# A change to a kernel

A Trainium2 kernel in raw Bass. Each change is traced through the code before it is run; then its result is given, and at the end why.

## The inputs

From the reference program:

~~~python
kernel_name = 'mk_adaln_d2_jaxref_r8_d8c63c'
~~~

The reference program's inputs, by name, type and shape:

~~~text
L0_attn_x: float32 [16, 256, 128]
L0_attn_Wattn: float32 [128, 384]
L0_attn_battn: float32 [384]
L0_attn_Wproj: float32 [128, 128]
L0_attn_bproj: float32 [128]
L0_attn_embk: float32 [128, 8]
L0_attn_embv: float32 [128, 8]
L0_ffn_gate_w: float32 [128, 8]
L0_ffn_c_fc: float32 [8, 128, 512]
L0_ffn_fc_bias: float32 [8, 1, 512]
L0_ffn_c_proj: float32 [8, 512, 128]
L0_ffn_proj_bias: float32 [8, 1, 128]
L0_c: float32 [16, 128]
L0_wmod: float32 [128, 768]
L1_attn_wq: float32 [128, 128]
L1_attn_bq: float32 [128]
L1_attn_wk: float32 [128, 128]
L1_attn_bk: float32 [128]
L1_attn_wv: float32 [128, 128]
L1_attn_bv: float32 [128]
L1_attn_wo: float32 [128, 128]
L1_attn_bo: float32 [128]
L1_attn_wi1: float32 [64, 128]
L1_attn_bi1: float32 [64]
L1_attn_wi2: float32 [1, 64]
L1_attn_bi2: float32 [1]
L1_ffn_Wr: float32 [128, 8]
L1_ffn_br: float32 [8]
L1_ffn_Wi: float32 [8, 128, 512]
L1_ffn_bi: float32 [8, 512]
L1_ffn_Wg: float32 [8, 128, 512]
L1_ffn_bg: float32 [8, 512]
L1_ffn_Wo: float32 [8, 512, 128]
L1_ffn_bo: float32 [8, 128]
L1_ffn_gamma: float32 [8, 128]
L1_ffn_beta: float32 [8, 128]
L1_c: float32 [16, 128]
L1_wmod: float32 [128, 768]
~~~

## The kernel

This version passes the check below. Parts that the changes do not touch are left out, as marked.

~~~python
from contextlib import ExitStack
import concourse.bass as bass
from concourse import mybir
ALU = mybir.AluOpType
ACT = mybir.ActivationFunctionType
AX = mybir.AxisListType
F32 = mybir.dt.float32
I32 = mybir.dt.int32
U32 = mybir.dt.uint32
BF16 = mybir.dt.bfloat16
P = 128
B, T, C, H = 16, 256, 128, 16
HD = C // H
NTOK = B * T
NT = NTOK // P
CH = 512
NCH = NTOK // CH
# ... lines 18 to 25 left out
E = 8
def view(ap, offset, dims):
    return bass.AP(ap.tensor, ap.offset + offset, [list(ap.ap[0])] + dims)
def wait(eng, sem, value):
    if isinstance(value, int) and value <= 0:
        return
    eng.wait_ge(sem, value)
def phase_semaphore(nc, k, name):
# ... lines 34 to 48 left out
def norm_phase(nc, k, name, layer, beside, r, counted):
    with ExitStack() as ctx:
        def sb(n, s, dt=F32):
            return ctx.enter_context(nc.sbuf_tensor(n + name, s, dt))
        def sem(n):
            return phase_semaphore(nc, k, n + name)
# ... lines 55 to 63 left out
        block = ctx.enter_context(nc.Block())
# ... lines 65 to 76 left out
        def _(pe):
            def turn_back(c):
                wait_normed(pe, c)
                wait(pe, h_ready, c - 1)
                for j in range(4):
                    m = pe.transpose(ps_out[:, c % 2, j * P:(j + 1) * P], normed[:, c % 3, j * P:(j + 1) * P], k.ident[:, :])
                m.then_inc(back, 1)
            def rows(c):
                pe.wait_ge(h_ready, c + 1)
                if c == 0:
                    pe.wait_ge(ident_copied, 2)
                for u in (2 * c, 2 * c + 1):
                    wait(pe, r.rows_act if (u - 3) % 2 == 0 else r.rows_dve, (u - 3) // 2 + 1)
                    for t in (2 * u, 2 * u + 1):
                        m = pe.matmul(ps_rows[:, u % 3, t % 2 * (C + E):(t % 2 + 1) * (C + E)], k.hT[:, t * P:(t + 1) * P],
                                      ident_w[:, :], start=True, stop=True)
                    m.then_inc(rows_turned, 1)
            for n in range(NCH + 1):
                if chunk(n):
                    turn_back(n)
                if chunk(n - 1):
                    rows(n - 1)
# ... lines 99 to 193 left out
def spread(sp, a, b, paced=None):
# ... lines 195 to 211 left out
def open_phase(nc, d, k, a):
    with ExitStack() as ctx:
        def sb(n, s, dt=F32):
            return ctx.enter_context(nc.sbuf_tensor(n, s, dt))
        def sem(n):
            return phase_semaphore(nc, k, n)
# ... lines 218 to 239 left out
        x_in = [sem(f"x_in{i}") for i in range(NCH)]
# ... lines 241 to 253 left out
        a.q_out = [sem(f"q_out{n}") for n in range(NCH)]
        block = ctx.enter_context(nc.Block())
        EARLY = 4
        @block.sync
        def _(sp):
# ... lines 259 to 271 left out
            sp.dma_start(bv[:, :], bass.AP(d["L0_attn_battn"].tensor, 2 * C, [[0, P], [1, C]])).then_inc(w_in, 16)
# ... lines 273 to 278 left out
            sp.dma_start(a.ev_line[0:NREL, :], bass.AP(emb_v.tensor, (NREL - 1) * HD, [[0, NREL], [1, HD]])).then_inc(line_out, 16)
            sp.dma_start(a.ev_line[2 * NREL:3 * NREL, :], bass.AP(emb_v.tensor, 0, [[0, NREL], [1, HD]])).then_inc(line_out, 16)
# ... lines 281 to 284 left out
            for l, name in enumerate(("L0_attn_bproj", "L1_attn_bo")):
                sp.dma_start(proj_bias[:, l, :], bass.AP(d[name].tensor, 0, [[0, B], [1, C]])).then_inc(bias_in, 16)
# ... lines 287 to 298 left out
            sp.dma_start(a.ev[:, :], bass.AP(a.ev_line.tensor, 0, [[HD, P], [1, T * HD]])).then_inc(table_in, 16)
# ... lines 300 to 306 left out
        def _(pool):
# ... lines 308 to 362 left out
            for n in range(EARLY, NCH):
# ... lines 364 to 377 left out
        def _(pe):
# ... lines 379 to 421 left out
            for i in range(3, NCH + 2):
                if i == 5:
                    modulation(1)
                if i <= NCH:
# ... lines 426 to 428 left out
        def _(act):
# ... lines 430 to 467 left out
            for i in range(2, NCH + 3):
                if i < NCH:
# ... lines 470 to 474 left out
                if i <= NCH:
                    modulate(i - 1)
        @block.vector
        def _(dve):
# ... lines 479 to 542 left out
            for i in range(2, NCH + 3):
                if i < NCH:
# ... lines 545 to 555 left out
def rel_attention_phase(nc, k, a):
    with ExitStack() as ctx:
        def sb(n, s, dt=F32):
            return ctx.enter_context(nc.sbuf_tensor(n, s, dt))
        def sem(n):
            return phase_semaphore(nc, k, n)
# ... lines 562 to 570 left out
        gates, wproj = sb("gates0", [P, 2, 2, C]), sb("wproj_b0", [P, 2, C])
# ... lines 572 to 580 left out
        inv_copied, y_ready, projd, added = (sem(n) for n in ("inv_copied", "y_ready", "projd", "added"))
        wproj_ready, x_biased, stats_ready = (sem(n) for n in ("wproj_ready", "x_biased", "stats_ready_x"))
        gates_in = [sem(f"gates_in0{i}") for i in range(2)]
        summed, inv_ready, inv_spread, inv_turned = (sem(n) for n in ("summed", "inv_ready", "inv_spread", "inv_turned"))
        folded = sem("folded")
        block = ctx.enter_context(nc.Block())
        PAIRS = NP * B
        STEPS = PAIRS + NP + 1
        def exists(m):
            return 0 <= m < PAIRS
# ... lines 591 to 618 left out
        def _(sp):
            def gate_rows(b):
                wait(sp, wproj_ready, b - 1)
                wait(sp, x_biased, b - 1)
                sp.dma_start(gates[:, b % 2, :, :], bass.AP(k.gate_dram.tensor, 6 * C * b, [[0, P], [1, 2 * C]])).then_inc(gates_in[b % 2], 16)
            spread(sp, a, 1)
            sp.wait_ge(a.gates_out, 32)
            for b in range(2, B):
                if b % 2 == 0:
                    sp.wait_ge(a.q_out[b // 2], 16)
                sp.wait_ge(a.rel_ready, b - 1)
                gate_rows(b - 2)
                spread(sp, a, b, score)
            gate_rows(B - 2)
            gate_rows(B - 1)
        @block.gpsimd
        def _(pool):
# ... lines 636 to 648 left out
            def gate_weights(b):
                pool.wait_ge(gates_in[b % 2], 16 * (b // 2 + 1))
                wait(pool, projd, b - 1)
                pool.tensor_tensor(wproj[:, b % 2, :], a.wproj[:, :], gates[:, b % 2, 0, :], ALU.mult).then_inc(wproj_ready, 1)
                xs = k.x[:, 2 * b:2 * b + 2, :]
                pool.tensor_tensor(xs, xs, view(gates[:, b % 2, 1, :], 0, [[0, 2], [1, C]]), ALU.add).then_inc(x_biased, 1)
# ... lines 655 to 662 left out
            for m in range(STEPS):
# ... lines 664 to 672 left out
                elif j == 1:
                    if b + 1 < B:
                        rel(pool, a, b + 1)
                elif j == 2:
# ... lines 677 to 681 left out
        def _(pe):
# ... lines 683 to 759 left out
            def project(b):
                pe.wait_ge(y_ready, b + 1)
# ... lines 762 to 766 left out
            for m in range(STEPS):
# ... lines 768 to 780 left out
                elif j == 1:
# ... lines 782 to 787 left out
                elif j == 2:
# ... lines 789 to 809 left out
        def _(dve):
# ... lines 811 to 825 left out
            def normalize(b):
# ... lines 827 to 830 left out
                dve.tensor_tensor(y_T[:, b % 2, :], ps_y[:, 0, :], inv_y[:, :], ALU.mult).then_inc(y_ready, 1)
# ... lines 832 to 897 left out
def sparse_loads(sp, d, a):
# ... lines 899 to 906 left out
    sp.dma_start(a.bi2[:, :], bass.AP(d["L1_attn_bi2"].tensor, 0, [[0, P], [1, 1]]),
                 allow_slow_non_contiguous=True).then_inc(a.w_in, 16)
    for i, name in enumerate(("bk", "bv")):
        sp.dma_start(a.bkv[:, i * C:(i + 1) * C],
                     bass.AP(d["L1_attn_" + name].tensor, 0, [[0, P], [1, C]])).then_inc(a.w_in, 16)
    sp.wait_ge(a.w_in, 16 * 11)
TINY = 2.0 ** -126
def middle_phase(nc, k, r, a):
    with ExitStack() as ctx:
        def sb(n, s, dt=F32):
            return ctx.enter_context(nc.sbuf_tensor(n, s, dt))
        def sem(n):
            return phase_semaphore(nc, k, n)
# ... lines 920 to 922 left out
        before = sb("before", [P, 2, T])
        got, rows_in = r.got, r.rows_in
        both = sb("both", [P, 2, 4, C])
        stats = sb("stats1", [P, 4, 6])
        moments = k.moments
        std, rstd, shift = sb("std1", [P, NT]), sb("rstd1", [P, NT]), sb("shift1", [P, NT])
# ... lines 929 to 932 left out
        imp_col = sb("imp_col", [P, NT])
# ... lines 934 to 940 left out
        part_ready, both_ready, gated, added = sem("part_ready"), sem("both_ready"), sem("gated_m"), sem("added0")
        gates, gates_in = r.gates, r.gates_in
        stats_ready, var_ready, std_ready = sem("stats_ready_m"), sem("var_ready_m"), sem("std_ready_m")
        rstd_ready, shift_ready, norm_done = sem("rstd_ready_m"), sem("shift_ready_m"), sem("norm_done_m")
        back, h_ready, const_ready = sem("back_m"), sem("h_ready_m"), sem("const_ready_m")
        w_turned, w_copied, wi2_ready, pool_step = sem("w_turned1"), sem("w_copied1"), sem("wi2_ready"), sem("pool_step_m")
        q_ready, kv_ready, hid_ready, imp_ready = sem("q_ready1"), sem("kv_ready1"), sem("hid_ready1"), sem("imp_ready1")
        q_copied, kv_copied, hid_copied, imp_copied = sem("q_copied1"), sem("kv_copied1"), sem("hid_copied1"), sem("imp_copied1")
        col_turned, col_ready, ranked, bq_ready = sem("col_turned"), sem("col_ready"), sem("ranked"), sem("bq_ready")
        block = ctx.enter_context(nc.Block())
# ... lines 951 to 970 stand in the diff
            step(pool.memset(a.head_mask[:, :], 1.0))
            for p in range(4):
                m = a.head_mask[4 * HD * p:4 * HD * (p + 1), :]
                step(pool.affine_select(out=m, in_=m, compare_op=ALU.is_ge, fill=0.0, base=0,
                                        pattern=[[-HD, 4]], channel_multiplier=1))
                step(pool.affine_select(out=m, in_=m, compare_op=ALU.is_ge, fill=0.0, base=HD - 1,
# ... lines 977 to 984 stand in the diff
                pe.wait_ge(norm_done, n + 1)
                wait(pe, h_ready, n)
                for j in range(4):
                    m = pe.transpose(ps_out[:, j * P:(j + 1) * P], normed[:, n % 2, j * P:(j + 1) * P], k.ident[:, :])
# ... lines 989 to 1026 left out
                if chunk(i - 3):
                    keys_values(i - 3, 0)
                    importance(i - 3)
                if chunk(i - 3):
                    keys_values(i - 3, 1)
# ... lines 1032 to 1038 stand in the diff
                    act.activation(part[:, n % 2, j, :], got[:, 0, t, :], ACT.Copy, scale=r.weight[:, t:t + 1]).then_inc(part_ready, 1)
            def deviation(n):
                act.wait_ge(var_ready, n + 1)
                act.activation(std[:, 4 * n:4 * n + 4], moments[:, 4 * n:4 * n + 4, 1], ACT.Sqrt,
                               bias=k.eps[:, 0:1]).then_inc(std_ready, 1)
# ... lines 1044 to 1085 left out
                if chunk(i - 3):
                    importance(i - 3)
                if chunk(i - 1):
                    deviation(i - 1)
                    normalize(i - 1)
# ... lines 1091 to 1096 stand in the diff
                dve.wait_ge(added, n + 1)
                wait(dve, var_ready, n)
                dve.nop(nofuse=True)
                for j in range(4):
# ... lines 1101 to 1107 left out
            def weigh(n):
                wait(dve, added, n - 1)
                dve.wait_ge(part_ready, 4 * (n + 1))
                for j in range(4):
                    t = 4 * n + j
                    dve.scalar_tensor_tensor(out=both[:, n % 2, j, :], in0=got[:, 1, t, :], scalar=r.weight[:, NT + t:NT + t + 1],
                                             in1=part[:, n % 2, j, :], op0=ALU.mult, op1=ALU.add).then_inc(both_ready, 1)
# ... lines 1115 to 1126 left out
            def rank(n):
                dve.wait_ge(col_turned, n + 1)
                if n == 0:
                    dve.wait_ge(const_ready, 1)
# ... lines 1131 to 1171 left out
def sparse_attention_phase(nc, k, a):
    with ExitStack() as ctx:
        def sb(n, s, dt=F32):
            return ctx.enter_context(nc.sbuf_tensor(n, s, dt))
        def sem(n):
            return phase_semaphore(nc, k, n)
# ... lines 1178 to 1189 left out
        gates, wo = sb("gates1", [P, B, 2, C]), sb("wo_b1", [P, 2, C])
# ... lines 1191 to 1197 left out
        y_done, inv_copied, y_ready, projd = (sem(n) for n in ("y_done1", "inv_copied1", "y_ready1", "projd1"))
        added, biased = sem("added1"), sem("biased1")
        gates_in, wo_ready = sem("gates_in1"), sem("wo_ready1")
# ... lines 1201 to 1204 left out
        block = ctx.enter_context(nc.Block())
        k_at, v_at, out_at = 0, P, 2 * P
        ROUNDS = 2 * B
        def exists(m):
            return 0 <= m < ROUNDS
# ... lines 1210 to 1212 left out
        def _(sp):
            sp.dma_start(gates[:, :, :, :].rearrange("p b i c -> p b (i c)"),
                         bass.AP(k.gate_dram.tensor, 3 * C, [[0, P], [6 * C, B], [1, 2 * C]])).then_inc(gates_in, 16)
            sp.wait_ge(values_clear, 1)
            for b in range(B):
                sp.wait_ge(v_ready, b + 1)
                wait(sp, y_ready, b - 2)
                for h, r, n, c, at in pieces:
                    sp.dma_start(view(v_flat[at:at + n, b % 3, c, :, :], HD * h, [[4 * HD, 4], [1, HD]]),
                                 view(v_rows[r:r + n, b % 2, :], HD * h, [[4 * HD, 4], [1, HD]])).then_inc(v_in[b % 2], 16)
        @block.tensor
        def _(pe):
# ... lines 1225 to 1253 left out
            def values(b, parts):
                pe.wait_ge(copied, 2 * CHUNKS * (b + 1))
                pe.wait_ge(v_in[b % 2], 16 * len(pieces) * (b // 2 + 1))
                wait(pe, y_ready, b)
# ... lines 1258 to 1266 left out
            def project(b):
                pe.wait_ge(y_ready, b + 1)
# ... lines 1269 to 1294 left out
        def _(dve):
# ... lines 1296 to 1310 left out
            def normalize(b):
                dve.wait_ge(inv_copied, b + 1)
                dve.tensor_tensor(y_T[:, b % 2, :], ps_y[:, 0, :], inv_y[:, :], ALU.mult).then_inc(y_ready, 1)
# ... lines 1314 to 1369 left out
        def _(pool):
# ... lines 1371 to 1395 left out
            def gate_weights(b):
                wait(pool, projd, b - 1)
                if b == 0:
                    pool.wait_ge(gates_in, 16)
                pool.tensor_tensor(wo[:, b % 2, :], a.wo_T[:, :], gates[:, b, 0, :], ALU.mult).then_inc(wo_ready, 1)
                xs = k.x[:, 2 * b:2 * b + 2, :]
                pool.tensor_tensor(xs, xs, view(gates[:, b, 1, :], 0, [[0, 2], [1, C]]), ALU.add).then_inc(biased, 1)
# ... lines 1403 to 1420 left out
TOPK = 2
FF = 4 * C
FK = FF // P
CAPACITY = int(1.25 * NTOK * TOPK / E)
XS = 2 * P
MAXH = NTOK // P
SC = NTOK * TOPK // P + E - 1
PAIR_TILES = (SC - E) // 2
XTILES = PAIR_TILES + SC - 2 * PAIR_TILES
def halves(j):
    return 2 if j < PAIR_TILES else 1
def first_half(j):
    return 2 * min(j, PAIR_TILES) + max(j - PAIR_TILES, 0)
KT = TOPK * NT
def route_tables(nc, k, r, name, gate_w, gate_b, weights):
    r.w_in, r.const_ready, pool_step = (phase_semaphore(nc, k, n + name) for n in ("w_in", "const_ready", "pool_step"))
# ... lines 1437 to 1439 left out
    def beside(block):
        @block.sync
        def _(sp):
            sp.dma_start(r.w[:, :], gate_w).then_inc(r.w_in, 16)
            if gate_b is not None:
                sp.dma_start(r.bias[:, :], bass.AP(gate_b.tensor, 0, [[0, P], [1, E]])).then_inc(r.w_in, 16)
            for f, (_, b) in enumerate(weights.fc):
                for g in range(FK):
                    sp.dma_start(r.fc_biases[:, :, f, g], b[:, g * P:(g + 1) * P].rearrange("e p -> p e"),
                                 allow_slow_non_contiguous=True).then_inc(r.tables_in, 16)
            for i, t in enumerate(weights.rows):
                sp.dma_start(r.out_rows[:, i, :, :], bass.AP(t.tensor, 0, [[0, P], [1, E * C]])).then_inc(r.tables_in, 16)
            for n in range(NCH):
                sp.wait_ge(r.rows_act, n + 1)
                sp.wait_ge(r.rows_dve, n + 1)
                sp.dma_start(k.h_dram.rearrange("(n p) c -> p n c", p=P)[:, 4 * n:4 * n + 4, :],
                             r.rows[:, 4 * n:4 * n + 4, 0:C]).then_inc(r.h_stored, 16)
        @block.gpsimd
        def _(pool):
            step = Chain(pool, pool_step)
            def count(out, pattern, base=0, channel_multiplier=0):
                step(pool.iota(out, pattern, base=base, channel_multiplier=channel_multiplier,
                               allow_small_or_imprecise_dtypes=True))
            step(pool.memset(r.later[:, :], 0.0))
            step(pool.affine_select(out=r.later[:, :], in_=r.later[:, :], compare_op=ALU.is_gt, fill=-1.0, base=0,
                                    pattern=[[1, P]], channel_multiplier=-1))
            count(r.prio[:, :], [[-1, E]], base=E)
            count(r.steps[:, :, :], [[0, E], [P, MAXH]])
            count(r.lane[:, :], [[1, P]])
            count(r.column[:, :], [[1, SC]])
            count(r.choice_id[:, :], [[P, KT]], base=1, channel_multiplier=1)
            count(r.slot_id[:, :], [[P, SC]], base=TOPK * NTOK + 1, channel_multiplier=1)
            count(r.tile_no[:, 0:PAIR_TILES, :], [[2, PAIR_TILES], [0, E]])
            count(r.tile_no[:, PAIR_TILES:XTILES, :], [[1, XTILES - PAIR_TILES], [0, E]], base=2 * PAIR_TILES)
            pool.sem_inc(r.const_ready, 1)
    return beside
GROUP = 8
def route_phase(nc, k, r, name, biased, capacity, weights):
    with ExitStack() as ctx:
        def sb(n, s, dt=F32):
            return ctx.enter_context(nc.sbuf_tensor(n + name, s, dt))
        def sem(n):
            return phase_semaphore(nc, k, n + name)
        logit = r.rows[:, :, C:C + E]
        hit = sb("hit", [P, TOPK, NT, E])
        eq = sb("eq", [P, NT, E])
        top = sb("top", [P, TOPK, NT])
        best = sb("best", [P, NT])
        gap = sb("gap", [P, NT])
        upto = sb("upto", [P, KT, E])
        rank = sb("rank_e", [P, KT, E])
        ranked = sb("ranked_e", [P, KT, E])
        keep = sb("keep", [P, KT])
        need = sb("need", [P, E])
        pairs_i, odd_i = sb("pairs_i", [P, E], I32), sb("odd_i", [P, E], I32)
        pairs, odd = sb("pairs", [P, E]), sb("odd", [P, E])
        past, past_odd = sb("past", [P, E]), sb("past_odd", [P, E])
        bound, top_half = sb("bound", [P, E]), sb("top_half", [P, 1])
        start, last = sb("start", [P, E]), sb("last", [P, E])
        late = sb("late", [P, KT, E])
        past_all = sb("past_all", [P, XTILES])
# ... lines 1501 to 1507 stand in the diff
        column_hit = sb("column_hit", [P, 2 * GROUP, SC])
        owner_T = sb("owner_T", [SC, P])
        owner = sb("owner", [P, SC])
        token_f, second, free = sb("token_f", [P, SC]), sb("second", [P, SC]), sb("free", [P, SC])
# ... lines 1512 to 1519 left out
        block = ctx.enter_context(nc.Block())
        @block.sync
        def _(sp):
            if r.resident:
                for e in range(E):
                    for f, (w, _) in enumerate(weights.fc):
                        sp.dma_start(r.fc[:, e, f, :], w[e, :, :]).then_inc(r.weights_in, 16)
                    sp.dma_start(r.proj[:, e, :, :], weights.proj[e, :, :].rearrange("(f p) c -> p f c", p=P)).then_inc(r.weights_in, 16)
            sp.wait_ge(r.h_stored, 16 * NCH)
        @block.tensor
        def _(pe):
            pe.wait_ge(r.const_ready, 1)
            pe.wait_ge(hit_ready, 1)
            h = hit[:, :, :, :].rearrange("p c t e -> p (c t e)")
            pe.matmul(ps[:, 0, :], later[:, :], h, start=True, stop=False)
            pe.wait_ge(upto_ready, 1)
            pe.matmul(ps[:, 1, 0:E], k.ones[:, :], upto[:, KT - 1, :], start=True, stop=True).then_inc(total_ready, 1)
            pe.matmul(ps[:, 0, :], k.ones[:, :], upto[:, :, :].rearrange("p n e -> p (n e)"), start=False, stop=True).then_inc(rank_ready, 1)
            for n in range(KT):
                if n % GROUP == 0:
                    pe.wait_ge(lane_ready, n // GROUP + 1)
                pe.wait_ge(column_ready, n + 1)
                pe.matmul(ps[0:SC, 2, 0:P], column_hit[:, n % (2 * GROUP), :], lane_hit[:, n // GROUP % 2, n % GROUP, :],
                          start=n == 0, stop=n == KT - 1).then_inc(placed, 1)
            pe.wait_ge(owner_copied, 1)
            pe.transpose(ps[:, 0, 0:SC], owner_T[:, :], k.ident[0:SC, 0:SC]).then_inc(owner_turned, 1)
        @block.scalar
        def _(act):
            act.wait_ge(gap_ready, 1)
            act.activation(gap[:, :], gap[:, :], ACT.Exp).then_inc(exp_ready, 1)
            for n in range(KT):
                if n % GROUP == 0:
                    act.wait_ge(eq_ready, n // GROUP + 1)
                wait(act, placed, n - 2 * GROUP + 1)
                act.activation(column_hit[:, n % (2 * GROUP), :], column_eq[:, n // GROUP % 2, n % GROUP, :], ACT.Copy,
                               scale=choice_id[:, n:n + 1]).then_inc(column_ready, 1)
            act.wait_ge(placed, KT)
            act.activation(owner_T[:, :], ps[0:SC, 2, 0:P], ACT.Copy).then_inc(owner_copied, 1)
        @block.vector
        def _(dve):
            step = Chain(dve, dve_step)
            def over_e(v, n=NT):
                return view(v, 0, [[1, n], [0, E]])
            def for_all(v, n=NT):
                return view(v, 0, [[0, n], [1, E]])
            dve.wait_ge(r.rows_act, NCH)
            dve.wait_ge(r.const_ready, 1)
# ... lines 1567 to 1569 left out
            for c in range(TOPK):
# ... lines 1571 to 1581 left out
            for e in range(E):
                m = dve.tensor_tensor_scan(view(upto[:, :, :], e, [[E, KT]]), k.ones[:, 0:KT],
                                           view(hits, e, [[E, KT]]), 0.0, ALU.mult, ALU.add)
# ... lines 1585 to 1588 left out
            step(dve.reciprocal(r.weight[:, 0:NT], best[:, :]))
            step(dve.tensor_tensor(r.weight[:, NT:KT], r.weight[:, 0:NT], gap[:, :], ALU.mult))
# ... lines 1591 to 1611 left out
            step(dve.tensor_tensor(late[:, :, :], place, for_all(bound[:, :], KT), ALU.is_ge))
            step(dve.tensor_tensor(late[:, :, :], late[:, :, :], for_all(last[:, :], KT), ALU.mult))
            step(dve.tensor_tensor(rank[:, :, :], place, for_all(start[:, :], KT), ALU.add))
            step(dve.tensor_tensor(rank[:, :, :], rank[:, :, :], late[:, :, :], ALU.add))
            step(dve.tensor_tensor(ranked[:, :, :], rank[:, :, :], hits, ALU.mult))
            step(dve.tensor_reduce(slot[:, :], ranked[:, :, :], AX.X, ALU.add))
            step(dve.tensor_copy(slot_i[:, :], slot[:, :]))
            step(dve.tensor_scalar(part_i[:, 0, :], slot_i[:, :], P.bit_length() - 1, None, ALU.logical_shift_right))
            step(dve.tensor_scalar(part_i[:, 1, :], slot_i[:, :], P - 1, None, ALU.bitwise_and))
            step(dve.tensor_copy(part_f[:, :, :], part_i[:, :, :]))
            for g in range(KT // GROUP):
                wait(dve, column_ready, GROUP * (g - 1))
                dve.tensor_tensor(column_eq[:, g % 2, :, :], view(column[:, :], 0, [[0, GROUP], [1, SC]]),
                                  view(part_f[:, 0, :], GROUP * g, [[1, GROUP], [0, SC]]), ALU.is_equal).then_inc(eq_ready, 1)
# ... lines 1626 to 1629 left out
            reached = view(late[:, 0, :], 0, [[E, XTILES], [1, E]])
            step(dve.tensor_scalar(past_all[:, :], view(at, 0, [[E, XTILES]]), top_half[:, 0:1], -float(E), ALU.is_ge, ALU.mult))
            step(dve.tensor_tensor(reached, at, for_all(past[:, :], XTILES), ALU.is_ge))
            step(dve.tensor_tensor(at, at, for_all(past_odd[:, :], XTILES), ALU.is_ge))
# ... lines 1634 to 1641 left out
            step(dve.tensor_copy(owner[:, :], ps[:, 0, 0:SC]))
# ... lines 1643 to 1650 left out
UNROLL = 4
ROWS = 8
LEAD = 2
def choice_rows(sp, k, r, n):
    for c in range(TOPK):
        first = c * NT + 4 * n
        sp.dma_start(r.got[:, c, 4 * n:4 * n + 4, :],
                     k.y_dram.rearrange("(n p) c -> p n c", p=P)[:, first:first + 4, :]).then_inc(r.rows_in[n], 16)
def expert_phase(nc, k, r, name, weights, gated, ahead):
# ... lines 1660 to 1663 left out
    with ExitStack() as ctx:
        def sb(n, s, dt=F32):
            return ctx.enter_context(nc.sbuf_tensor(n + name, s, dt))
        def sem(n):
            return phase_semaphore(nc, k, n + name)
        fc = sb("fc", [P, UNROLL, nf, FF])
        proj = sb("proj", [P, UNROLL, FK, C])
        fc_bias = sb("fc_bias", [P, UNROLL, nf * FK])
# ... lines 1672 to 1675 left out
        act2 = sb("act2", [P, 2, FK, XS]) if gated else None
        y = sb("y", [P, UNROLL, 2, C])
# ... lines 1678 to 1680 left out
        if gated:
# ... lines 1682 to 1690 left out
        w_in = [sem(f"w_in{i}_") for i in range(UNROLL)]
        x_in = [sem(f"x_in{i}_") for i in range(ROWS)]
        x_turned, x_copied, fc_ready, act_ready = sem("x_turned"), sem("x_copied"), sem("fc_ready"), sem("act_ready")
        g_ready, out_ready, out_read, y_ready = sem("g_ready"), sem("out_ready"), sem("out_read"), sem("y_ready")
        stored = [sem(f"stored{i}_") for i in range(UNROLL)]
        block = ctx.enter_context(nc.Block())
        def exists(j):
# ... lines 1698 to 1703 stand in the diff
        def _(sp):
            if gated:
                sp.wait_ge(halved, 1)
            else:
                sp.wait_ge(tables_in, 16 * (nf * FK + nr))
            for j in range(0 if resident else XTILES):
                s = j % UNROLL
                wait(sp, out_ready, j - UNROLL + 1)
                e = sp.value_load(r.expert[0:1, j:j + 1], min_val=0, max_val=E - 1)
                for f, (w, _) in enumerate(weights.fc):
                    sp.dma_start(fc[:, s, f, :], w[bass.ds(e, 1), :, :].rearrange("o p f -> (o p) f")).then_inc(w_in[s], 16)
                sp.dma_start(proj[:, s, :, :], weights.proj[bass.ds(e, 1), :, :].rearrange("o (f p) c -> p (o f) c", p=P)).then_inc(w_in[s], 16)
                sp.dma_start(fc_bias[:, s, :], fc_biases[:, bass.ds(e, 1), :, :]).then_inc(w_in[s], 16)
# ... lines 1717 to 1725 stand in the diff
            def first_layer(n):
                slot, w = n % UNROLL, P * halves(n)
                if resident:
                    pe.wait_ge(w_copied, n + 1)
                else:
                    pe.wait_ge(w_in[slot], 16 * nw * count(n))
                pe.wait_ge(x_copied, n + 1)
                for g in range(2):
                    for l in range(nf):
                        wait(pe, act_ready, 2 * nf * (n - 1) + g * nf + l + 1)
                        for f in (2 * g, 2 * g + 1):
                            m = pe.matmul(ps_h[:, l, g, f % 2, 0:w], fc[:, slot, l, f * P:(f + 1) * P], x_T[:, slot % 2, 0:w],
                                          start=True, stop=True)
                        m.then_inc(fc_ready, 1)
            def turn(n):
                slot = n % ROWS
                pe.wait_ge(x_in[slot], 16 * moved(n, ROWS))
                wait(pe, x_copied, n)
                for h in range(halves(n)):
                    m = pe.transpose(ps_x[:, h * P:(h + 1) * P], x_rows[:, slot, h, :], k.ident[:, :])
                m.then_inc(x_turned, 1)
            def second_layer(j):
                s = j % UNROLL
                pe.wait_ge(g_ready if gated else act_ready, 2 * j + 2)
                wait(pe, out_read if gated else y_ready, j - 1)
                for h in range(halves(j)):
# ... lines 1752 to 1755 left out
            for j in range(-2, XTILES):
# ... lines 1757 to 1763 left out
        def _(act):
            def copy_weights(n):
                s = n % UNROLL
                wait(act, out_ready, n - UNROLL + 1)
                wait(act, act_ready, 2 * nf * (n - UNROLL + 1))
                e = act.value_load(r.expert[0:1, n:n + 1], min_val=0, max_val=E - 1)
                act.activation(fc[:, s, :, :].rearrange("p l f -> p (l f)"), r.fc[:, bass.ds(e, 1), :, :].rearrange("p o l f -> p (o l f)"), ACT.Copy)
                act.activation(fc_bias[:, s, :], fc_biases[:, bass.ds(e, 1), :, :].rearrange("p o l f -> p (o l f)"), ACT.Copy)
                act.activation(proj[:, s, :, :].rearrange("p f c -> p (f c)"), r.proj[:, bass.ds(e, 1), :, :].rearrange("p o f c -> p (o f c)"),
                               ACT.Copy).then_inc(w_copied, 1)
            if resident:
                act.wait_ge(r.weights_in, 16 * E * (nf + 1))
                act.wait_ge(tables_in, 16 * (nf * FK + nr))
                if gated:
# ... lines 1778 to 1780 left out
            for n in range(-1, XTILES + 1):
                if exists(n):
                    if resident:
                        act.wait_ge(w_copied, n + 1)
                    slot, w = n % UNROLL, P * halves(n)
                    for g in range(2):
                        for l in range(nf):
# ... lines 1788 to 1790 left out
                            for f in (2 * g, 2 * g + 1):
                                m = act.activation(out[:, slot % 2, f, 0:w], ps_h[:, l, g, f % 2, 0:w],
                                                   ACT.Tanh if l else ACT.Gelu, scale=0.5 if l else 1.0,
                                                   bias=fc_bias[:, slot, l * FK + f:l * FK + f + 1])
                            m.then_inc(act_ready, 1)
                n = n + 1
                if exists(n):
                    act.wait_ge(x_turned, n + 1)
                    wait(act, fc_ready, 2 * nf * (n - 1))
                    act.activation(x_T[:, n % 2, 0:P * halves(n)], ps_x[:, 0:P * halves(n)], ACT.Copy).then_inc(x_copied, 1)
# ... lines 1801 to 1803 left out
        def _(dve):
            dve.wait_ge(tables_in, 16 * (nf * FK + nr))
            if gated:
                dve.tensor_scalar(fc_biases[:, :, 1, :], fc_biases[:, :, 1, :], 0.5, None, ALU.mult).then_inc(halved, 1)
            def gate(n, g):
                slot, w = n % 2, P * halves(n)
                dve.wait_ge(act_ready, 4 * n + 2 * g + 2)
                a1 = act1[:, slot, 2 * g:2 * g + 2, 0:w]
                dve.scalar_tensor_tensor(out=a1, in0=act2[:, slot, 2 * g:2 * g + 2, 0:w], scalar=1.0, in1=a1,
                                         op0=ALU.add, op1=ALU.mult).then_inc(g_ready, 1)
            def rows(j):
                e = dve.value_load(r.expert[0:1, bass.ds(j, 1)], min_val=0, max_val=E - 1)
                return [view(out_rows[:, i, bass.ds(e, 1), :], 0, [[1, C]]) for i in range(nr)]
# ... lines 1817 to 1823 stand in the diff
                out_b, = rows(j)
                dve.wait_ge(out_ready, j + 1)
                y_free(j)
                dve.tensor_tensor(y[:, s, 0:halves(j), :], ps_o[:, s % 2, 0:P * halves(j)].rearrange("p (h c) -> p h c", c=C),
                                  each(out_b, j), ALU.add).then_inc(y_ready, 1)
            def residual(j, out_b):
                s = j % UNROLL
                n = halves(j)
# ... lines 1832 to 1847 left out
            def normalize(j, gamma, beta):
                s = j % UNROLL
                dve.wait_ge(inv_ready, j + 1)
                y_free(j)
                for h in range(halves(j)):
# ... lines 1853 to 1856 left out
                for h in range(halves(j)):
                    m = dve.scalar_tensor_tensor(out=y[:, s, h, :], in0=y[:, s, h, :], scalar=inv_std[:, s % 2, h:h + 1],
                                                 in1=beta, op0=ALU.mult, op1=ALU.add)
                m.then_inc(y_ready, 1)
            held = {}
            for j in range(-1, XTILES + 1):
                if gated:
                    if exists(j):
                        held[j] = rows(j)
                    if exists(j + 1):
                        gate(j + 1, 0)
                    if exists(j):
                        residual(j, held[j][0])
                    if exists(j + 1):
                        gate(j + 1, 1)
                    if exists(j - 1):
                        normalize(j - 1, held[j - 1][1], held[j - 1][2])
                elif exists(j):
                    finish(j)
        @block.gpsimd
        def _(pool):
            if gated:
                pool.memset(exponent[:, :], -0.5).then_inc(exponent_ready, 1)
                pool.wait_ge(exponent_ready, 1)
            def gather(j):
                slot = j % ROWS
                for h in range(halves(j)):
                    c = first_half(j) + h
                    pool.indirect_dma_start(out=x_rows[:, slot, h, :], out_offset=None, in_=k.h_dram,
                                            in_offset=bass.IndirectOffsetOnAxis(ap=r.token[:, c:c + 1], axis=0)).then_inc(x_in[slot], 16)
            def scatter(j):
                slot = j % UNROLL
                pool.wait_ge(y_ready, j + 1)
                pool.nop(nofuse=True)
                for h in range(halves(j)):
                    c = first_half(j) + h
                    pool.indirect_dma_start(out=k.y_dram, out_offset=bass.IndirectOffsetOnAxis(ap=r.dest[:, c:c + 1], axis=0),
                                            in_=y[:, slot, h, :], in_offset=None).then_inc(stored[slot], 16)
# ... lines 1895 to 1902 stand in the diff
                if exists(j + ROWS):
# ... lines 1904 to 1910 stand in the diff
                if gated and exists(j - 1):
                    scatter(j - 1)
def final_phase(nc, d, k, r):
    with ExitStack() as ctx:
        def sb(n, s, dt=F32):
            return ctx.enter_context(nc.sbuf_tensor(n, s, dt))
        def sem(n):
            return phase_semaphore(nc, k, n)
        got, rows_in = r.got, r.rows_in
        part = ctx.enter_context(nc.psum_tensor("ps_part_f", [P, 3, 4, C], F32))
        both = sb("both_f", [P, 3, 4, C])
        part_ready, both_ready, gated, added = sem("part_ready_f"), sem("both_ready_f"), sem("gated_f"), sem("added_f")
        gates, gates_in, stored = r.gates, r.gates_in, sem("stored_f")
        block = ctx.enter_context(nc.Block())
        def chunk(n):
            return 0 <= n < NCH
        @block.scalar
        def _(act):
            for n in range(NCH):
                act.wait_ge(rows_in[n], 16 * TOPK)
                wait(act, both_ready, 4 * (n - 2))
                for j in range(4):
                    t = 4 * n + j
                    act.activation(part[:, n % 3, j, :], got[:, 0, t, :], ACT.Copy, scale=r.weight[:, t:t + 1]).then_inc(part_ready, 1)
        @block.vector
        def _(dve):
            def weigh(n):
                wait(dve, added, n - 2)
                dve.wait_ge(part_ready, 4 * (n + 1))
                for j in range(4):
                    t = 4 * n + j
                    dve.scalar_tensor_tensor(out=both[:, n % 3, j, :], in0=got[:, 1, t, :], scalar=r.weight[:, NT + t:NT + t + 1],
                                             in1=part[:, n % 3, j, :], op0=ALU.mult, op1=ALU.add).then_inc(both_ready, 1)
            def add(n):
                dve.wait_ge(gated, n + 1)
                xs = k.x[:, 4 * n:4 * n + 4, :]
                dve.tensor_tensor(xs, xs, both[:, n % 3, :, :], ALU.add).then_inc(added, 1)
            for i in range(NCH + 1):
                if chunk(i):
                    weigh(i)
                if chunk(i - 1):
                    add(i - 1)
        @block.gpsimd
        def _(pool):
            pool.wait_ge(gates_in, 16)
            for n in range(NCH):
                pool.wait_ge(both_ready, 4 * (n + 1))
                y = view(both[:, n % 3, 0, :], 0, [[2 * C, 2], [C, 2], [1, C]])
                pool.tensor_tensor(y, y, view(gates[:, 2 * n, :], 0, [[C, 2], [0, 2], [1, C]]), ALU.mult).then_inc(gated, 1)
        @block.sync
        def _(sp):
            for n in range(LEAD, NCH):
                choice_rows(sp, k, r, n)
            out = d["out"].rearrange("(n p) c -> p n c", p=P)
            for n in range(NCH):
                sp.wait_ge(added, n + 1)
                sp.dma_start(out[:, 4 * n:4 * n + 4, :], k.x[:, 4 * n:4 * n + 4, :]).then_inc(stored, 16)
            sp.wait_ge(stored, 16 * NCH)
def experts(nc, d, k, name, layer, gate_w, gate_b, capacity, weights, gated, ahead, then):
    with ExitStack() as ctx:
        def sb(n, s, dt=F32):
            return ctx.enter_context(nc.sbuf_tensor(n + name, s, dt))
# ... lines 1973 to 1978 stand in the diff
        r.fc_biases, r.out_rows = sb("fc_biases", [P, E, len(weights.fc), FK]), sb("out_rows", [P, len(weights.rows), E, C])
        with ExitStack() as early:
            def tb(n, s):
                return early.enter_context(nc.sbuf_tensor(n + name, s, F32))
            k.hT = tb("hT", [P, NTOK])
            r.w, r.bias, r.prio, r.later = tb("gate_w", [P, E]), tb("gate_b", [P, E]), tb("prio", [P, E]), tb("earlier", [P, P])
            r.steps, r.tile_no = tb("steps", [P, E, MAXH]), tb("tile_no", [P, XTILES, E])
            r.lane, r.column = tb("lane", [P, P]), tb("column", [P, SC])
            r.choice_id = tb("choice_id", [P, KT])
            r.slot_id = tb("slot_id", [P, SC])
            r.rows = tb("h_rows", [P, NT, C + E])
            norm_phase(nc, k, "_n" + name, layer, route_tables(nc, k, r, name, gate_w, gate_b, weights), r, layer == 0)
            route_phase(nc, k, r, name, gate_b is not None, capacity, weights)
        r.got = sb("got", [P, TOPK, NT, C])
        r.gates, r.gates_in, r.gates_at = sb("gates", [P, B, C]), phase_semaphore(nc, k, "gates_in_" + name), (3 * layer + 2) * C
        r.rows_in = [phase_semaphore(nc, k, f"rows_in{n}_" + name) for n in range(NCH)]
        expert_phase(nc, k, r, "_x" + name, weights, gated, ahead)
# ... lines 1996 to 2002 left out
def layers_between(nc, d, k):
    with ExitStack() as ctx:
        def sb(n, s, dt=F32):
            return ctx.enter_context(nc.sbuf_tensor(n, s, dt))
        a = Place()
        a.qT, a.kv = sb("qT1", [P, NTOK]), sb("kv1", [P, NT, 2 * C])
        a.wo_T = sb("wo_T", [P, C])
        a.rank, a.places = sb("rank", [P, NT]), sb("places", [P, KEPT])
        a.head_mask = sb("head_mask1", [P, 4])
        with ExitStack() as early:
# ... lines 2013 to 2018 left out
            a.w_in = phase_semaphore(nc, k, "w_in1")
# ... lines 2020 to 2036 left out
def build(nc, d):
    with ExitStack() as ctx:
        def sb(n, s, dt=F32):
            return ctx.enter_context(nc.sbuf_tensor(n, s, dt))
        k = Place()
        k.semaphores = []
        k.ident, k.ones, k.eps = sb("ident", [P, P]), sb("ones", [P, P]), sb("eps", [P, 1])
        k.mod = sb("mod", [P, 2, 4, B])
        k.x = sb("x", [P, NT, C])
# ... lines 2046 to 2051 stand in the diff
        layer1_experts(nc, d, k)
def layer0_attention(nc, d, k):
    with ExitStack() as ctx:
        def sb(n, s, dt=F32):
            return ctx.enter_context(nc.sbuf_tensor(n, s, dt))
        a = Place()
        a.ev_line = nc.dram_tensor("ev_line", (3 * NREL, HD), F32, kind="Internal").ap()
        a.q_dram = nc.dram_tensor("q_dram", (P, NTOK), F32, kind="Internal").ap()
        a.qT, a.kT, a.v = sb("qT0", [P, NTOK]), sb("kT0", [P, NTOK]), sb("v0", [P, NT * C])
# ... lines 2061 to 2065 left out
        a.row_no, a.row_part, a.row_t = sb("row_no", [P, 1], I32), sb("row_part", [P, 1], I32), sb("row_t", [P, 1])
# ... lines 2067 to 2090 left out
def kernel(**inputs):
# ... lines 2092 to 2096 left out
    for name in INPUTS:
        arrays[name] = np.ascontiguousarray(inputs[name])
        d[name] = nc.dram_tensor(name, arrays[name].shape, F32, kind="ExternalInput").ap()
    d["x"] = d["L0_attn_x"].rearrange("b t c -> (b t) c")
    out = nc.dram_tensor("out", (B, T, C), F32, kind="ExternalOutput").ap()
# ... lines 2102 to 2104 left out
~~~

## The check

Each version is built for the chip and then run in the instruction-level simulator with its race detector on. The run must end, and the outputs must be finite and agree with the reference within bounds. A version can fail by a data race, a semaphore race, a deadlock, NaN or inf, wrong values, a read of memory that it has not written, or a refusal by the build. The simulator fills memory that was never written with NaN and refuses most reads of bytes that still belong to an earlier tile.

## Change 1, to the kernel above

~~~diff
--- before.py
+++ after.py
@@ -951,20 +951,17 @@
         STEPS = NCH + 5
         def chunk(n):
             return 0 <= n < NCH
-        @block.sync
-        def _(sp):
-            for n in range(LEAD, NCH):
-                choice_rows(sp, k, r, n)
         @block.gpsimd
         def _(pool):
             step = Chain(pool, pool_step)
-            def gate(n):
-                pool.wait_ge(both_ready, 4 * (n + 1))
-                if n == 0:
-                    pool.wait_ge(gates_in, 16)
-                y = view(both[:, n % 2, 0, :], 0, [[2 * C, 2], [C, 2], [1, C]])
-                pool.tensor_tensor(y, y, view(gates[:, 2 * n, :], 0, [[C, 2], [0, 2], [1, C]]), ALU.mult).then_inc(gated, 1)
-            gate(0)
+            def choices(n):
+                for t in range(4 * n, 4 * n + 4):
+                    for c in range(TOPK):
+                        pool.indirect_dma_start(out=got[:, c, t, :], out_offset=None, in_=k.y_slots,
+                                                in_offset=bass.IndirectOffsetOnAxis(ap=r.slot[:, c * NT + t:c * NT + t + 1], axis=0)
+                                                ).then_inc(rows_in[n], 16)
+            choices(0)
+            choices(1)
             step(pool.memset(before[:, :, :], -TINY))
             step(pool.affine_select(out=before[:, :, :], in_=before[:, :, :], compare_op=ALU.is_gt, fill=0.0, base=0,
                                     pattern=[[P, 2], [-1, T]], channel_multiplier=1))
@@ -977,8 +974,8 @@
                                         pattern=[[HD, 4]], channel_multiplier=-1))
             pool.iota(a.places[:, :], [[1, KEPT]], base=0, channel_multiplier=0,
                       allow_small_or_imprecise_dtypes=True).then_inc(const_ready, 1)
-            for n in range(1, NCH):
-                gate(n)
+            for n in range(2, NCH):
+                choices(n)
         @block.tensor
         def _(pe):
             def to_columns(n):
@@ -1032,7 +1029,7 @@
         @block.scalar
         def _(act):
             def weigh(n):
-                act.wait_ge(rows_in[n], 16 * TOPK)
+                act.wait_ge(rows_in[n], 16 * TOPK * 4)
                 wait(act, both_ready, 4 * (n - 1))
                 for j in range(4):
                     t = 4 * n + j
@@ -1091,6 +1088,11 @@
         @block.vector
         def _(dve):
             def statistics(n):
+                dve.wait_ge(both_ready, 4 * (n + 1))
+                if n == 0:
+                    dve.wait_ge(gates_in, 16)
+                y = view(both[:, n % 2, 0, :], 0, [[2 * C, 2], [C, 2], [1, C]])
+                dve.tensor_tensor(y, y, view(gates[:, 2 * n, :], 0, [[C, 2], [0, 2], [1, C]]), ALU.mult).then_inc(gated, 1)
                 dve.wait_ge(gated, n + 1)
                 xs = k.x[:, 4 * n:4 * n + 4, :]
                 dve.tensor_tensor(xs, xs, both[:, n % 2, :, :], ALU.add).then_inc(added, 1)
@@ -1501,7 +1503,7 @@
         more = sb("more", [P, E, MAXH])
         slot = sb("slot_f", [P, KT])
         tile_e = sb("tile_e", [P, XTILES])
-        slot_i, part_i = sb("slot_i", [P, KT], I32), sb("part_i", [P, 2, KT], I32)
+        slot_i, part_i = r.slot, sb("part_i", [P, 2, KT], I32)
         part_f = sb("part_f", [P, 2, KT])
         lane_hit = sb("lane_hit", [P, 2, GROUP, P])
         column_eq = sb("column_eq", [P, 2, GROUP, SC])
@@ -1698,6 +1700,8 @@
             return 0 <= j < XTILES
         def count(j):
             return j // UNROLL + 1
+        def arrived(j):
+            return moved(j) if gated else count(j) if j >= 0 else 0
         def moved(j, ring=UNROLL):
             return sum(halves(i) for i in range(j % ring, j + 1, ring)) if j >= 0 else 0
         @block.sync
@@ -1717,9 +1721,14 @@
             if ahead:
                 ahead(sp)
             sp.dma_start(r.gates[:, :, :], bass.AP(k.gate_dram.tensor, r.gates_at, [[0, P], [6 * C, B], [1, C]])).then_inc(r.gates_in, 16)
+            for j in range(0 if gated else XTILES):
+                sp.wait_ge(y_ready, j + 1)
+                c, n = first_half(j), halves(j)
+                sp.dma_start(k.y_slots[c * P:(c + n) * P, :].rearrange("(h p) c -> p h c", p=P),
+                             y[:, j % UNROLL, 0:n, :]).then_inc(stored[j % UNROLL], 16)
             for i in range(UNROLL):
-                sp.wait_ge(stored[i], 16 * moved(XTILES - 1 - (XTILES - 1 - i) % UNROLL))
-            for n in range(LEAD):
+                sp.wait_ge(stored[i], 16 * arrived(XTILES - 1 - (XTILES - 1 - i) % UNROLL))
+            for n in range(LEAD if gated else 0):
                 choice_rows(sp, k, r, n)
         @block.tensor
         def _(pe):
@@ -1817,7 +1826,7 @@
             def each(row, j):
                 return view(row, 0, [[0, halves(j)], [1, C]])
             def y_free(j):
-                wait(dve, stored[j % UNROLL], 16 * moved(j - UNROLL))
+                wait(dve, stored[j % UNROLL], 16 * arrived(j - UNROLL))
                 dve.nop(nofuse=True)
             def finish(j):
                 s = j % UNROLL
@@ -1895,8 +1904,6 @@
             for j in range(ROWS):
                 gather(j)
             for j in range(XTILES + 1):
-                if not gated and exists(j - 1):
-                    scatter(j - 1)
                 if gated and exists(j):
                     pool.wait_ge(var_ready, j + 1)
                     pool.tensor_tensor(inv_std[:, j % 2, 0:halves(j)], moments[:, j % 2, 0:halves(j), 1], exponent[:, 0:halves(j)], ALU.pow).then_inc(inv_ready, 1)
@@ -1904,7 +1911,7 @@
                     if gated:
                         pool.wait_ge(out_read, j + 1)
                         pool.nop(nofuse=True)
-                    elif j == 0:
+                    else:
                         pool.wait_ge(x_turned, j + 1)
                         pool.nop(nofuse=True)
                     gather(j + ROWS)
@@ -1973,6 +1980,7 @@
         r = Place()
         r.weight, r.expert = sb("weight", [P, KT]), sb("expert", [P, XTILES], I32)
         r.token, r.dest = sb("token", [P, SC], I32), sb("dest", [P, SC], I32)
+        r.slot = sb("slot", [P, KT], I32)
         r.resident = True
         if r.resident:
             r.fc, r.proj = sb("fc_all", [P, E, len(weights.fc), FF]), sb("proj_all", [P, E, FK, C])
@@ -2046,6 +2054,7 @@
         k.moments = sb("moments_x", [P, NT, 2])
         k.gate_dram = nc.dram_tensor("gate_dram", (B, 2, 3, C), F32, kind="Internal").ap()
         k.h_dram = nc.dram_tensor("h_dram", (NTOK, C), F32, kind="Internal").ap()
+        k.y_slots = nc.dram_tensor("y_slots", (SC * P, C), F32, kind="Internal").ap()
         k.y_dram = nc.dram_tensor("y_dram", (TOPK * NTOK + SC * P, C), F32, kind="Internal").ap()
         layer0_attention(nc, d, k)
         layers_between(nc, d, k)
~~~

### Trace

1. The hunks in order.
   - middle_phase, sync: the `choice_rows` loop goes.
   - middle_phase, gpsimd: `gate` goes; `choices(n)` gathers rows of `k.y_slots` into `got` by `r.slot`, incrementing `rows_in[n]`. `choices(0)` and `choices(1)` come first, 2 to 7 after the constants.
   - scalar: the `rows_in` wait grows to 16 * TOPK * 4.
   - vector: the gate multiply moves into `statistics`.
   - route_phase: `slot_i` becomes `r.slot`.
   - expert_phase: `arrived`; a store loop on sync when not gated; `y_free` uses `arrived`; pool loses the ungated `scatter`; the wait on `x_turned` now holds for every ungated j.
   - experts: `r.slot`, [P, 64] I32. build: DRAM `y_slots`, (SC * P, C).

2. Constants: NTOK = 4096, NT = 32, NCH = 8, KT = 64. SC = 64 + 7 = 71, PAIR_TILES = 63 // 2 = 31, XTILES = 31 + 71 - 62 = 40.

3. Do the stores cover `y_slots`? For j = 0, c = 0, n = 2: rows 0 to 255. For j = 30, c = 60: columns 60 and 61. For j = 31, c = 62, n = 1. For j = 39, c = 62 + 8 = 70: rows 8960 to 9087. 62 + 9 = 71 columns, so all 9088 rows are written. The destination `(h p) c -> p h c` is [128, n, 128] and the source `y[:, j % UNROLL, 0:n, :]` has the same shape. The SBUF side has partitions in dim 0 only.

4. Does `slot` name the same row? The table splits it by `logical_shift_right` by 7 into a column and `bitwise_and` 127 into a lane. These match iotas `r.column` and `r.lane`, both of base 0, and the owner matrix is [SC, P]. Tile j's half h uses column `first_half(j) + h` of `r.token`, lane = partition. The store puts that at row c * 128 + p, which is slot itself. The index columns `c * NT + t` follow KT order, as `r.weight[:, NT + t]` does for choice 1.

5. What of a choice dropped by capacity? Before the change, `choice_rows` read rows 0 to 8191 of `y_dram` whole, one row per choice, and only placed choices are scattered there. An unplaced choice would have left an unwritten row, so in the passing version every choice had a slot; SC is also sized for all 8192 choices with E - 1 extra tiles. Slots therefore lie in 0 to 9087. The lines that form `place` and `keep` are left out; whether a later left-out line rewrites `slot_i` cannot be seen.

6. The store's semaphore. Sync waits `y_ready` >= j + 1, met by `finish(j)`'s completion increment. `finish` for j = 0 to 3 calls `y_free` with arrived of a negative number, 0. For j = 4: arrived(0) = 1, wait 16. For j = 39: arrived(35) = 35 // 4 + 1 = 9, wait 144, nine stores (3, 7, ..., 35). Can two stores on one semaphore be in flight together? Store 4 needs `y_ready` 5, which needs `finish(4)`, which waited `stored[0]` >= 16. They are serial, so each full 16 belongs to one DMA. The final waits: i = 0 gives index 36, i = 3 gives 39, each count 10, wait 160; ten stores per slot.

7. Does sync reach the stores without a cycle? Resident mode is set True, so its weight loop has zero trips. `ahead` and the gates DMA precede; `sparse_loads` ends on a wait for its own DMAs. DVE needs sync only from `y_free(4)` on, after sync can have stored tile 0. PE's `wait(pe, y_ready, j - 1)` needs DVE alone. No cycle.

8. Waits that left with the ungated `scatter`: `y_ready` >= j before gather(j + 8). The gather overwrites `x_rows` slot j % 8, read by turn(j). The replacement `pool.wait_ge(x_turned, j + 1)` covers precisely that read, at j = 0, at 16, and at 31 (gather 39). turn(j) itself waited for the full `x_in` count, so the ring semaphore has no overlapping users. Pool's `scatter` was also the only ungated reader of `y`; sync now is.

9. Middle-phase gathers. choices(n) issues 4 * 2 = 8 DMAs of 16, 128 on `rows_in[n]`; the scalar wait is 16 * 2 * 4 = 128, the full count, so no partial completion satisfies it. With the `n < LEAD` prefetch under `LEAD if gated else 0`, nothing else adds to `rows_in` there. DVE's read of `got[:, 1, t, :]` follows `part_ready`, incremented after the scalar wait. `got` holds all 32 t, so no slot is reused. Each gather has a [P, C] target and [P, 1] index, the form of the h gather. `y_slots` is complete: sync waited on all `stored` before its block ended, and middle_phase is a later `nc.Block`.

10. Could 64 unthrottled Pool gathers overflow the descriptor carveout? The Trainium skill's page on DMA: Bandwidth & Descriptors gives 16-byte descriptors and 16 partitions per ring; 64 * 128 * 16 = 128 KiB per side against at most 16 partitions * 16 KiB. That fits by count.

11. The gate on DVE. For n = 0: `both_ready` >= 4 from weigh(0), on the same engine. Is weigh(n) queued before statistics(n)? The loop is left out, but formerly statistics(n) waited on Pool's `gated`, which needed `both_ready` 4(n + 1) from DVE, so the order is already required. The multiply waits on `both_ready`, the add on `gated` >= n + 1: both same-engine read-after-writes have semaphores. weigh(n + 2) rewrites `both[n % 2]` after `added` >= n + 1. `gates_in` 16 is waited at n = 0. Operands are three free dims, all SBUF from partition 0; Pool's former work needs nothing special of the engine.

12. Pool's constants have no dependency on the removed gates. `before` is a fresh tile, and its chain and `const_ready` are unchanged.

13. Is middle_phase fed only by the ungated layer, final_phase by the gated? final_phase keeps 16 * TOPK and starts at LEAD, so it needs `gated` true in layer 1. The calls are left out. Layer 1 still scatters to `y_dram` before its `choice_rows` reads, so leaving it unwritten in layer 0 does no harm there.

14. Space: `r.slot` costs 256 bytes per partition outside route_phase and replaces an equal tile inside it. Growth is small.

15. No fault is found. The riskiest new access is the indirect read of `y_slots` by `r.slot`; the store of all 71 columns with the `stored` waits, and the wait for 128, close it. The residue lies in left-out slot arithmetic and call arguments. The forecast is a pass.

Verdict before the run: it passes the check (chance of passing: 85 in 100).

### Result

The version failed with a data race.

~~~text
RaceCondition: Serialization hazard (Pool instruction with Q7 core 2 reading SBUF partitions 32-47 then Pool instruction with Q7 core 0 reading SBUF partitions 32-47): the earlier instruction completes at semaphore $134 >= 128 and engine Pool has only waited for $134 >= 0 when the current instruction issues; two Q7 cores both reading, or both writing, the same 16 SBUF partitions at the same time can corrupt data and hang the Pool engine (seen on trn2 hardware). Make the Pool engine wait for the earlier instruction's completion before it issues the current one.
Earlier instruction:
I-14471 :  PL DMACopy out=[dt.float32@got_m0_set+4480:[[8192, 128], [1, 128]]] in=[dt.float32@y_slots_set:[[128, 9088], [1, 128]], dt.int32@slot_m0_set+35:[[64, 128], [1, 1]], R[Pool_last_index_14469]] queue=qPoolDynamic mode=Copy oob_is_err=True cce_op=AluOpType.bypass single_packet=False ant_dge_precooked=False  update:S[rows_in0__m0]+=16
Current instruction:
I-14506 :  PL TensorScalarAffineSelect wait:S[pool_step_m]>=5 out=[dt.float32@head_mask1_set+128:[[4, 32], [1, 4]]] in=[R[Pool_zero], dt.float32@head_mask1_set+128:[[4, 32], [1, 4]]] base=0 pattern=[[-8, 4]] channel_multiplier=1 compare_op=AluOpType.is_ge fill_value=nan  update:S[pool_step_m]++1
~~~

## Trying a fix

The message pairs two Pool instructions. The earlier one is the last gather of `choices(0)`: its index is column 35 of `r.slot`, c = 1 and t = 3, and its increment brings `rows_in[0]` ($134) to 8 * 16 = 128. Q7 core 2 reads that index on partitions 32-47. The current one is the first `affine_select` for p = 1, on `head_mask` partitions 32-63; its cores count from the operand's start, so core 0 reads 32-47. Its wait, `pool_step_m` >= 5, covers only the constants. Pool never waited for $134. The added lines `choices(0)` and `choices(1)` before the constants set this off; p = 2 and 3 and the gathers on `rows_in[1]` share the slip. Pool must have both full counts before the loop. Waiting there keeps the early gathers and lets the full-partition constants run beside them. Step 12 looked at the removed gates, `before` and the chain, not at the added gathers.

~~~diff
--- before.py
+++ after.py
@@ -967,4 +967,6 @@
                                     pattern=[[P, 2], [-1, T]], channel_multiplier=1))
             step(pool.memset(a.head_mask[:, :], 1.0))
+            for n in range(2):
+                pool.wait_ge(rows_in[n], 16 * TOPK * 4)
             for p in range(4):
                 m = a.head_mask[4 * HD * p:4 * HD * (p + 1), :]
~~~

Both waits ask for 128, the total of eight gathers each, so no early gather still reads its index when a shifted select starts. Those gathers depend on nothing later, so no cycle arises. Gathers from `choices(2)` on follow `iota`, which likely carries the chain's wait for the last select. `const_ready` only comes later. The remaining risk is a second fault hidden behind this one, in left-out slot arithmetic or in the moved gate. Chance of passing: 83 in 100.

The patched version passed the check.

The run confirms the two waits for 128 as a cure; the patched version was not run on a chip. They hold the mask selects, `iota`, `const_ready` and `choices(2)` onward behind 16 gathers. "Pool must have both full counts before the loop" is too strong: p = 0 starts at partition 0, and all gathers could instead follow the selects. That `iota` carries the chain's wait is a guess at the left-out `Chain`.

## Why change 1 failed

The rule that two Q7 cores may not both read the same 16 partitions unordered is the message's. The Trainium skill's GPSIMD page adds that consecutive Pool instructions are no barrier between cores. A chip is exposed too: the hazard can corrupt data or hang Pool. Before the change these selects had no gathers beside them in the block, since `choice_rows` ran on sync without an index.

The trace in hindsight. Step 12 went wrong: "Pool's constants have no dependency on the removed gates." It considered data and the chain, and never set the new gathers beside the `affine_select` lines that follow them on Pool. Disjoint buffers do not make such neighbours safe. The printed `m = a.head_mask[4 * HD * p:4 * HD * (p + 1), :]` gives starts 0, 32, 64 and 96, while each index `r.slot[:, ...]` starts at 0.

Step 9 checked the gathers' target, index shape and consumer wait, but not what Pool issues next. Step 10's 128 KiB leaves out the completion descriptors, which does not alter the outcome. Step 15's "No fault is found" and its forecast of a pass were false. It named the indirect read of `y_slots` as the riskiest access; the read of the index in SBUF was the fault. The counts in steps 2, 3, 6 and 8 hold on recount. The patched version's pass also bears out the moved gate and the slot route as far as the check tests them.

To carry over. When an indirect DMA is added on Pool, compare the start partition of its index operand with those of the Pool compute instructions before and after it; where they differ and two different Q7 cores both read, or both write, the same 16 partitions, look for a wait by Pool on the earlier instruction's completion, even if the buffers are disjoint.
